# A change to a kernel

A Trainium2 kernel in Tile. Each change is traced through the code before it is run; then its result is given, and at the end why.

## The inputs

From the reference program:

~~~python
kernel_name = 'mk_decoder_preln_d2_seqx_r4_004f61'
~~~

The reference program's inputs, by name, type and shape:

~~~text
x: float32 [32, 100, 256]
ctx_768: float32 [32, 361, 192]
mask_BxS2_bk0: bool [32, 361]
mask_1x1xSxS2_bk0: bool [1, 1, 100, 361]
L0_attn_w_qkv: float32 [256, 768]
L0_attn_w_proj: float32 [256, 256]
L0_xattn_ln_x_g: float32 [192]
L0_xattn_ln_x_b: float32 [192]
L0_xattn_ln_l_g: float32 [256]
L0_xattn_ln_l_b: float32 [256]
L0_xattn_qn_g: float32 [64]
L0_xattn_kn_g: float32 [64]
L0_xattn_Wq: float32 [256, 256]
L0_xattn_Wkv: float32 [512, 192]
L0_xattn_Wlkv: float32 [512, 256]
L0_xattn_Wo: float32 [256, 256]
L0_xattn_bo: float32 [256]
L0_ffn_in_proj_w: float32 [768, 256]
L0_ffn_in_proj_b: float32 [768]
L0_ffn_out_proj_w: float32 [256, 256]
L0_ffn_out_proj_b: float32 [256]
L0_ffn_gate_w: float32 [8, 256]
L0_ffn_gate_b: float32 [8]
L0_ffn_expert_w: float32 [8, 256, 256]
L0_ffn_expert_b: float32 [8, 256]
L0_ffn_ln1_w: float32 [256]
L0_ffn_ln1_b: float32 [256]
L0_ffn_ln2_w: float32 [256]
L0_ffn_ln2_b: float32 [256]
L1_attn_wq: float32 [256, 256]
L1_attn_bq: float32 [256]
L1_attn_wk: float32 [256, 256]
L1_attn_bk: float32 [256]
L1_attn_wv: float32 [256, 256]
L1_attn_bv: float32 [256]
L1_attn_wo: float32 [256, 256]
L1_attn_bo: float32 [256]
L1_attn_w1: float32 [16, 256]
L1_attn_b1: float32 [256]
L1_attn_w2: float32 [256, 16]
L1_attn_b2: float32 [16]
L1_attn_hadamard: float32 [8, 8]
L1_attn_rot: float32 [16, 8, 3]
L1_xattn_ln_gamma: float32 [256]
L1_xattn_ln_beta: float32 [256]
L1_xattn_Wq: float32 [256, 1024]
L1_xattn_Wkv: float32 [192, 2048]
L1_xattn_Wo: float32 [1024, 256]
L1_xattn_bo: float32 [256]
L1_ffn_shared_w1: float32 [1024, 256]
L1_ffn_shared_w2: float32 [256, 1024]
L1_ffn_experts_w1: float32 [8, 1024, 256]
L1_ffn_experts_w2: float32 [8, 256, 1024]
L1_ffn_gate_w: float32 [8, 256]
~~~

## The kernel

This version passes the check below. Parts that the changes do not touch are left out, as marked.

~~~python
from contextlib import ExitStack
import numpy as np
import concourse.bass as bass
import concourse.tile as tile
from concourse import mybir
from concourse.masks import make_identity
from concourse._compat import with_exitstack
F32 = mybir.dt.float32
U8 = mybir.dt.uint8
U32 = mybir.dt.uint32
I32 = mybir.dt.int32
AF = mybir.ActivationFunctionType
ALU = mybir.AluOpType
AX = mybir.AxisListType
P = 128
B, T, D = 32, 100, 256
S2, DC = 361, 192
G = 4
NG = B // G
GT = G * T
H = 16
XH = 4
E = 8
HID = 1024
NTOK = B * T
NCH = NTOK // 128
# ... lines 27 to 31 left out
CCH = [(0, 128), (128, 128), (256, 105)]
# ... lines 33 to 37 left out
COLS = [
    ("x0_xg", 2), ("x0_xb", 2), ("x0_lg", 2), ("x0_lb", 2), ("x0_qg", 1), ("x0_kg", 1),
# ... lines 40 to 43 left out
    at, out = 0, {}
# ... lines 45 to 49 left out
COL_AT, N_COLS = places(COLS)
@with_exitstack
def kernel_body(ctx: ExitStack, tc: tile.TileContext, io: dict, out: bass.AP):
    nc = tc.nc
    const = ctx.enter_context(tc.tile_pool(name="const", bufs=1))
    small = ctx.enter_context(tc.tile_pool(name="small", bufs=3))
    dram = ctx.enter_context(tc.tile_pool(name="dram", bufs=1, space=bass.MemoryType.DRAM))
    psum = {}
    def share_psum(**bufs):
        for name in list(psum)[::-1]:
            psum.pop(name)[0].__exit__(None, None, None)
        for name, n in bufs.items():
            cm = tc.tile_pool(name=name, bufs=n, space=bass.MemoryType.PSUM)
            psum[name] = cm, cm.__enter__()
    share_psum(sc=2, mm=3, po=1)
    def sc_tile():
        return psum["sc"][1].tile([P, 2, 512], F32, tag="sc", name="sc")
    def mm_tile():
        return psum["mm"][1].tile([P, 512], F32, tag="mm", name="mm")
    def po_tile():
        return psum["po"][1].tile([P, 512], F32, tag="po", name="po")
    ident = const.tile([P, P], F32, name="ident")
    make_identity(nc, ident)
    neghalf = const.tile([P, G], F32, name="neghalf")
    nc.gpsimd.memset(neghalf, -0.5)
    half = const.tile([P, 8], F32, name="half")
    nc.gpsimd.memset(half, 0.5)
# ... lines 77 to 83 left out
    def row(name, n=T):
        a, b = ROW_AT[name]
        return rows[:n, a:b]
    def col(name, i=0, n=P):
        a, _ = COL_AT[name]
        return cols[:n, a + i : a + i + 1]
    def bc(ap, axis, n):
        ap = ap.unsqueeze(axis)
        shape = list(ap.shape)
        shape[axis] = n
        return ap.to_broadcast(shape)
    turn = [0]
    def evac(dst, src):
# ... lines 97 to 99 left out
        else:
            nc.scalar.copy(dst, src)
    def evac_affine(dst, src, scale=None, bias=None):
        turn[0] += 1
        if turn[0] % 2 == 0:
            nc.scalar.activation(
                dst, src, AF.Identity, bias=0.0 if bias is None else bias,
                scale=1.0 if scale is None else scale,
            )
        elif scale is None:
            nc.vector.tensor_scalar(dst, src, bias, None, ALU.add)
        elif bias is None:
            nc.vector.tensor_scalar(dst, src, scale, None, ALU.mult)
        else:
            nc.vector.tensor_scalar(dst, src, scale, bias, ALU.mult, ALU.add)
    def stats(src, n, np_=T, twice=False, tag=""):
        st = small.tile([P, G, 6], F32, tag="st", name="st")
        mv = norms.tile([P, G, 2], F32, tag="mv" + tag, name="mv")
        va = small.tile([P, G], F32, tag="va", name="va")
# ... lines 119 to 139 left out
    def transposed(dst, src, gain=None, bias=None, tiles=None):
        if tiles is None:
            ps = sc_tile()
            ps = [ps[:, 0, :], ps[:, 1, :]]
        else:
            ps = [tiles() for _ in range(2)]
        for c in range(2):
            for i in range(G):
                nc.tensor.transpose(
                    ps[c][:, i * T : (i + 1) * T], src[:, i, c * P : (c + 1) * P], ident[:T, :T]
                )
        for c in range(2):
            if gain is None:
                evac(dst[:, c, :], ps[c][:, :GT])
            else:
                evac_affine(dst[:, c, :], ps[c][:, :GT], col(gain, c), col(bias, c))
# ... lines 156 to 159 left out
    def in_order(more=mybir.EngineType.Pool):
# ... lines 161 to 166 left out
    def load_x(g):
        nc.sync.dma_start(xs[g], io["x"][g * G : (g + 1) * G].rearrange("b t d -> t b d"))
# ... lines 169 to 174 left out
    def close_weights(n):
        wt_open.pop(n).__exit__(None, None, None)
    def weight(pool, name, k, n, p=P):
        t = pool.tile([p, k // p, n], F32, tag=name, name=name)
        nc.sync.dma_start(t, io[name].rearrange("(c p) n -> p c n", p=p))
        return t
    def plain(pool, name, shape):
        t = pool.tile(shape, F32, tag=name, name=name)
        nc.sync.dma_start(t, io[name])
# ... lines 184 to 186 left out
    nc.scalar.dma_start(causal, io["causal"])
    a0_w = weight(w0, "a0_w", D, 768)
    nc.scalar.dma_start(cols, io["cols"])
    nc.scalar.dma_start(rows, io["rows"].to_broadcast([P, N_ROWS]))
# ... lines 191 to 193 left out
    def heads_attention(pool, w, wo, bias, norm, turn, res, fill):
        qTs, kTs, vas, sms, exs, eTs, backs, oTs, turned_ = {}, {}, {}, {}, {}, {}, {}, {}, {}
        def queries_or_keys(g, m):
            if m == 0:
                qTs[g] = pool.tile([P, 2, 2, GT], F32, tag="qT", name="qT")
                kTs[g] = pool.tile([P, 2, GT], F32, tag="kT", name="kT")
# ... lines 200 to 205 left out
            if m < 2:
                for e, keep in enumerate((col("even"), col("odd"))):
                    dst = qTs[g][:, e, c, :]
                    if e == 0:
                        nc.scalar.activation(
                            dst, ps[:, :GT], AF.Identity, scale=keep,
                            bias=0.0 if bias is None else qbias[:, c : c + 1],
                        )
                    elif bias is None:
                        nc.vector.tensor_scalar(dst, ps[:, :GT], keep, None, ALU.mult)
                    else:
                        nc.vector.tensor_scalar(
                            dst, ps[:, :GT], col(bias[0], c), keep, ALU.add, ALU.mult
                        )
            elif bias is None:
                nc.scalar.copy(kTs[g][:, c, :], ps[:, :GT])
            else:
                nc.scalar.activation(
                    kTs[g][:, c, :], ps[:, :GT], AF.Identity, bias=col(bias[1], c)
                )
        if bias is not None:
            qbias = pool.tile([P, 2], F32, name="qbias", bufs=1)
            for c in range(2):
                nc.vector.tensor_tensor(
                    qbias[:, c : c + 1], col(bias[0], c), col("even"), ALU.mult
                )
        def values(s):
# ... lines 233 to 243 left out
            if bias is None:
                nc.scalar.copy(v3[:, :, 0:16], p3)
            else:
                nc.vector.tensor_tensor(
                    v3[:, :, 0:16], p3, row(bias[2]).rearrange("p (h d) -> p h d", d=16), ALU.add
                )
            vas[s] = va
        def scores(s):
            g, i = s // G, s % G
            tok = slice(i * T, (i + 1) * T)
            both = [sc_tile() for _ in range(2)]
            for j in range(4):
                for r in range(4):
                    p0, c, e = 32 * r, j // 2, j % 2
                    nc.tensor.matmul(
                        both[r // 2][:T, r % 2, j * T : (j + 1) * T],
                        qTs[g][p0 : p0 + 32, e, c, tok], kTs[g][p0 : p0 + 32, c, tok],
                        start=True, stop=True,
                    )
            return both
        def masked(s, hf, ps):
            sm = pool.tile([T, 8, T], F32, tag="s", name="s", bufs=3)
            nc.vector.tensor_tensor(
                sm.rearrange("p (r j) k -> p r j k", r=2),
                ps[:T, :, :GT].rearrange("p r (j k) -> p r j k", k=T),
                bc(bc(causal, 1, 4), 1, 2), ALU.add,
            )
            sms[s, hf] = sm
        def lowered(s, hf):
            sm = sms[s, hf]
            nmx = small.tile([T, 8], F32, tag="nmx", name="nmx")
            nc.vector.tensor_reduce(nmx, sm, AX.X, ALU.max, negate=True)
            nc.gpsimd.tensor_tensor(sm, sm, bc(nmx, 2, T), ALU.add)
        def exponentials(s, hf):
            ex = pool.tile([T, 8, T], F32, tag="ex", name="ex", bufs=4)
            nc.scalar.activation(ex, sms.pop((s, hf)), AF.Exp, scale=0.25)
            exs[s, hf] = ex
        def turn_weights(s):
            for r in range(4):
                pt = mm_tile()
                for j in range(4):
                    nc.tensor.transpose(
                        pt[:T, j * T : (j + 1) * T], exs[s, r // 2][:, 4 * (r % 2) + j, :],
                        ident[:T, :T],
# ... lines 288 to 290 left out
                if r == 2:
                    nc.vector.tensor_copy(dst, pt[:T, :GT])
                else:
                    nc.scalar.copy(dst, pt[:T, :GT])
                eTs[s, r] = eT
            exs.pop((s, 0)), exs.pop((s, 1))
        def sums(s):
            po = po_tile()
            for r in range(4):
                for j in range(4):
                    h0 = (8 * (j // 2) + 2 * r + j % 2) * 17
                    nc.tensor.matmul(
                        po[32 * j : 32 * j + 32, r * T : (r + 1) * T], vas[s][:, h0 : h0 + 32],
                        eTs[s, r][:, j, :], start=True, stop=True, tile_position=(0, 32 * j),
                    )
            back = pool.tile([P, GT], F32, tag="back", name="back")
            nc.scalar.copy(back, po[:, :GT])
            backs[s] = back
            vas.pop(s)
        def divided(s):
            pt = mm_tile()
            for r in range(4):
                nc.tensor.transpose(
                    pt[:T, r * P : (r + 1) * P], backs[s][:, r * T : (r + 1) * T], ident
                )
            p3 = pt[:T, :].rearrange("p (h d) -> p h d", d=32)
            rc = small.tile([T, H], F32, tag="rc", name="rc")
            nc.vector.reciprocal(rc, p3[:, :, 16])
            o = pool.tile([T, H, 16], F32, tag="o", name="o")
            nc.vector.tensor_tensor(o, p3[:, :, 0:16], bc(rc, 2, 16), ALU.mult)
            backs[s] = o
        def turn_sums(s):
            pt = mm_tile()
            for c in range(2):
                nc.tensor.transpose(
                    pt[:, c * T : (c + 1) * T],
                    backs[s][:, 8 * c : 8 * c + 8, :].rearrange("p h d -> p (h d)"),
                    ident[:T, :T],
                )
            oT = pool.tile([P, 2, T], F32, tag="oT", name="oT")
            nc.scalar.copy(oT.rearrange("p c t -> p (c t)"), pt[:, : 2 * T])
            oTs[s] = oT
            backs.pop(s)
        def output(s):
            oT = oTs.pop(s)
# ... lines 336 to 338 left out
        with in_order():
# ... lines 340 to 345 left out
            ps = scores(0)
            for hf in range(2):
                masked(0, hf, ps[hf])
                lowered(0, hf)
                exponentials(0, hf)
            for part in range(3):
                norm(1, part)
            for s in range(B + 1 + fill.steps):
                g, i = s // G + 1, s % G
                more = s + 1 < B
                if more:
                    ps = scores(s + 1)
# ... lines 358 to 368 left out
                if 1 <= s <= B:
                    divided(s - 1)
                if more:
                    masked(s + 1, 1, ps[1])
                if s < B:
                    turn_weights(s)
                fill(s, 1)
                if more:
                    lowered(s + 1, 1)
                    values(s + 1)
                if 1 <= s <= B:
                    turn_sums(s - 1)
                if more:
                    exponentials(s + 1, 0)
                if s < B:
                    sums(s)
                fill(s, 2)
                if 1 <= s <= B:
                    output(s - 1)
                if more:
                    exponentials(s + 1, 1)
                if i == 3 and g + 1 < NG:
                    norm(g + 1, 2)
                fill(s, 3)
    w1 = open_weights(1)
    x0_wa = w1.tile([P, 512], F32, name="x0_wa")
    nc.sync.dma_start(x0_wa, io["x0_wkv"][0:P])
    x0_wb = w1.tile([P, D], F32, name="x0_wb")
    for e in range(2):
        nc.sync.dma_start(x0_wb[64 * e : 64 * e + 64], io["x0_wkv"][P:DC, e * D : (e + 1) * D])
    x0_wl = weight(w1, "x0_wl", D, 768)
    x0_wo = weight(w1, "x0_wo", D, D)
    with tc.tile_pool(name="a0", bufs=2) as pool:
        xns = {}
        def norm(g, part):
            if part == 0:
                xns[g] = stats(xs[g], G, tag="n")
            elif part == 1:
                xn = pool.tile([T, G, D], F32, tag="xn", name="xn")
                centered(xn, xs[g], G, xns[g])
                xns[g] = xn
        def turn_group(g):
            xT = pool.tile([P, 2, GT], F32, tag="xT", name="xT", bufs=3)
            transposed(xT, xns.pop(g), tiles=mm_tile)
            return xT, xT
        def res(s, ps):
            xi = xs[s // G][:, s % G, :]
            nc.vector.tensor_tensor(xi, xi, ps, ALU.add)
        def fill(s, part):
            pass
        fill.steps = 0
        heads_attention(pool, a0_w, a0_wo, None, norm, turn_group, res, fill)
    close_weights(0)
    w2 = open_weights(2)
    f0_w = weight(w2, "f0_w", D, 768)
    f0_wo = weight(w2, "f0_wo", D, D)
    f0_wg = weight(w2, "f0_wg", D, E)
    f0_we = weight(w2, "f0_we", D, E * D)
    f0_eb = plain(w2, "f0_eb", [E, D])
# ... lines 428 to 433 stand in the diff
            cb = fixed.tile([P, 3, DC], F32, tag=f"cb{n}", name=f"cb{n}")
            nc.gpsimd.memset(cb[96:128, 2, :], 0.0)
            cbuf.append(cb)
            mb = fixed.tile([T, NK], F32, tag=f"mb{n}", name=f"mb{n}")
            nc.gpsimd.memset(mb[:, S2:], 0.0)
            mbuf.append(mb)
        for n in range(3):
            kb = fixed.tile([P, 5, D], F32, tag=f"kb{n}", name=f"kb{n}")
            nc.gpsimd.memset(kb[96:128, 2:5, :], 0.0)
            kbuf.append(kb)
        gains = fixed.tile([P, 1], F32, name="gains")
        nc.vector.tensor_scalar(gains, col("x0_qg"), col("x0_kg"), -0.125, ALU.mult, ALU.mult)
        def latents(g, part):
            if part == 0:
                lns[g] = stats(xs[g], G, twice=True, tag="l")
            else:
                ln = pool.tile([T, G, D], F32, tag="ln", name="ln", bufs=1)
                centered(ln, xs[g], G, lns[g])
                lns[g] = ln
        def latents_turned(ln):
            lnT = pool.tile([P, 2, GT], F32, tag="lnT", name="lnT")
            transposed(lnT, ln, "x0_lg", "x0_lb", tiles=mm_tile)
            return lnT
        cbs, cns, cTs, kbs, kns, vbs, kTs, exs, eTs, oTs = {}, {}, {}, {}, {}, {}, {}, {}, {}, {}
        def context(b):
            cb = cbuf[b % 2]
            nc.sync.dma_start(
                cb[:, 0:2, :], io["ctx"][b, 0:256].rearrange("(c p) d -> p c d", p=P)
            )
            nc.sync.dma_start(cb[:105, 2, :], io["ctx"][b, 256:S2])
            cbs[b] = cb
        def context_normed(b, part):
            if part == 0:
                cns[b] = stats(cbs[b], 3, P, tag="c")
            else:
# ... lines 469 to 534 stand in the diff
            project(
                ps[:T, :], [lnT[:, c, tok] for c in range(2)],
                [x0_wl[:, c, 0:512] for c in range(2)],
            )
            nc.scalar.copy(kb[:T, 3:5, :].rearrange("p k d -> p (k d)"), ps[:T, :])
            ps = mm_tile()
            project(
                ps[:T, :D], [lnT[:, c, tok] for c in range(2)],
# ... lines 543 to 550 stand in the diff
            nc.vector.tensor_reduce(
                ss, kns[b].rearrange("p k (h d) -> p (k h) d", d=64), AX.X, ALU.add
            )
            rt = small.tile([P, 5 * XH], F32, tag="rt", name="rt")
            nc.gpsimd.tensor_tensor(
                rt, ss, half[:, 0:1].to_broadcast([P, 5 * XH]), ALU.pow
            )
            kns[b] = rt
        def keys_normed(b):
            rn = small.tile([P, 5 * XH], F32, tag="rn", name="rn")
            nc.vector.tensor_scalar(rn, kns[b], 0.125, 1e-8, ALU.mult, ALU.max)
            nc.vector.reciprocal(rn, rn)
            kn_ = pool.tile([P, 5, D], F32, tag="kn", name="kn")
            nc.gpsimd.tensor_tensor(
                kn_.rearrange("p k (h d) -> p (k h) d", d=64),
                kbs.pop(b).rearrange("p k (h d) -> p (k h) d", d=64), bc(rn, 2, 64), ALU.mult,
            )
            kns[b] = kn_
        def keys_turned(b, c):
            if c == 0:
                kTs[b] = [
                    pool.tile([P, 2, NK], F32, tag="kT", name="kT"),
                    pool.tile([P, 2, T], F32, tag="qT", name="qT"),
                ]
            kT, qT = kTs[b]
            kn_ = kns[b]
            pt = mm_tile()
            for k, (k0, kn) in enumerate(kch):
                nc.tensor.transpose(
                    pt[:, k0 : k0 + kn], kn_[:kn, k, c * P : (c + 1) * P], ident[:kn, :kn]
                )
            if c == 0:
                nc.scalar.copy(kT[:, c, :], pt[:, :NK])
                return
            nc.vector.tensor_copy(kT[:, c, :], pt[:, :NK])
            pt = mm_tile()
            for c in range(2):
                nc.tensor.transpose(
                    pt[:, c * T : (c + 1) * T], kn_[:T, 4, c * P : (c + 1) * P], ident[:T, :T]
                )
            nc.vector.tensor_scalar(
# ... lines 592 to 616 stand in the diff
                nc.vector.tensor_tensor_reduce(
                    s[:, e, :], ps[:T, e, :NK], mbuf[b % 2], 1.0, 3.4e38, ALU.add, ALU.min,
                    nmx[:, e : e + 1],
                )
                nc.scalar.activation(
# ... lines 622 to 634 stand in the diff
                eTs[b] = pool.tile([P, 4, XH, T], F32, tag="eT", name="eT", bufs=1)
            k0, kn = kch[k]
            pt = mm_tile()
            for h in range(XH):
                nc.tensor.transpose(
                    pt[:kn, h * T : (h + 1) * T], ex[:, h, k0 : k0 + kn], ident[:T, :T]
                )
            dst = eTs[b][:kn, k].rearrange("p h t -> p (h t)")
            if k == 1:
                nc.vector.tensor_copy(dst, pt[:kn, : XH * T])
            else:
                nc.scalar.copy(dst, pt[:kn, : XH * T])
# ... lines 647 to 653 stand in the diff
                        h = 2 * c + e
                        nc.tensor.matmul(
                            po[64 * e : 64 * e + 64, c * T : (c + 1) * T],
# ... lines 657 to 662 stand in the diff
        def output(b):
            oT = oTs.pop(b)
            ps = mm_tile()
            project(
                ps[:T, :D], [oT[:, c, :] for c in range(2)],
                [x0_wo[:, c, :] for c in range(2)],
            )
            xi = xs[b // G][:, b % G, :]
            nc.vector.tensor_tensor(xi, xi, ps[:T, :D], ALU.add)
            nc.gpsimd.tensor_tensor(xi, xi, row("x0_bo"), ALU.add)
        lns, lnTs = {}, {}
        def at(b, f, *args):
            if 0 <= b < B:
                f(b, *args)
        with in_order():
            for b in range(2):
                context(b)
            context_normed(0, 0)
            latents(0, 0)
            context_normed(0, 1)
            latents(0, 1)
            context_normed(1, 0)
# ... lines 685 to 716 stand in the diff
        idf = small.tile([P, G, 2], F32, tag="idf", name="idf")
        hot = small.tile([P, 2, G, 8], F32, tag="hot", name="hot")
        for i in range(n):
            nc.vector.max(top[:np_, i, :], val[:, i, :])
            nc.vector.max_index(idx[:np_, i, :], top[:np_, i, :], val[:, i, :])
        nc.vector.tensor_copy(idf[:np_, :n, :], idx[:np_, :n, 0:2])
        for k in range(2):
            nc.vector.tensor_tensor(
                hot[:np_, k, :n, :], bc(iota8[:np_], 1, n),
                idf[:np_, :n, k : k + 1].to_broadcast([np_, n, 8]), ALU.is_equal,
            )
        return top, hot
    close_weights(1)
    w3 = open_weights(3)
    a1_w = weight(w3, "a1_w", D, 768)
    a1_wo = weight(w3, "a1_wo", D, D)
    a1_w1 = w3.tile([P, 2, D], F32, name="a1_w1")
    nc.gpsimd.memset(a1_w1, 0.0)
    for r in range(4):
        for e in range(2):
            p0 = 32 * r + 16 * e
            nc.sync.dma_start(a1_w1[p0 : p0 + 16, e, :], io["a1_w1"])
# ... lines 739 to 746 left out
    with tc.tile_pool(name="f0", bufs=2) as pool:
        xls = {}
        xrs = {}
        def norm(g, part):
# ... lines 751 to 753 left out
            if part == 1:
# ... lines 755 to 759 left out
                nc.gpsimd.tensor_tensor(xr, xl, bc(rope[:, 0, :], 1, G), ALU.mult)
            xl, (xr, xw) = xls[g], xrs[g]
            xl2 = xl.rearrange("p g (d two) -> p g d two", two=2)
            xw2 = xw.rearrange("p g (d two) -> p g d two", two=2)
            sn2 = rope[:, 1, :].rearrange("p (d two) -> p d two", two=2)
            e = part - 1
            nc.gpsimd.tensor_tensor(
                xw2[:, :, :, e], xl2[:, :, :, 1 - e], bc(sn2[:, :, e], 1, G), ALU.mult
# ... lines 768 to 770 left out
        def turn_group(g):
            xrT = pool.tile([P, 2, GT], F32, tag="xrT", name="xrT")
            transposed(xrT, xrs.pop(g)[0], tiles=mm_tile)
# ... lines 774 to 781 left out
        def rows_of(g, part):
            xl = xls[g]
            if part == 0:
                nc.gpsimd.tensor_tensor(xl, xl, bc(row("f0_bo"), 1, G), ALU.add)
            elif part == 1:
                parts[g] = stats(xl, G, tag="r")
            else:
                x1 = pool.tile([T, G, D], F32, tag="x1", name="x1")
                centered(x1, xl, G, parts[g])
                nc.gpsimd.tensor_tensor(x1, x1, bc(row("f0_ln1w"), 1, G), ALU.mult)
                nc.gpsimd.tensor_tensor(x1, x1, bc(row("f0_ln1b"), 1, G), ALU.add)
                x1s[g] = x1
                xls.pop(g)
        def gating(g, part):
            if part == 0:
# ... lines 797 to 805 left out
                lg = small.tile([T, G, E], F32, tag="lg", name="lg")
                nc.vector.tensor_tensor(
                    lg, pg[:T, : G * E].rearrange("p (g e) -> p g e", e=E),
                    bc(row("f0_gb"), 1, G), ALU.add,
                )
                nmx = small.tile([T, G], F32, tag="nmg", name="nmg")
                nc.vector.tensor_reduce(nmx, lg, AX.X, ALU.max, negate=True)
                nc.vector.tensor_tensor(lg, lg, bc(nmx, 2, E), ALU.add)
# ... lines 814 to 816 left out
            lg = parts.pop(g)
            sm = small.tile([T, G], F32, tag="smg", name="smg")
            nc.vector.tensor_reduce(sm, lg, AX.X, ALU.add)
            nc.vector.reciprocal(sm, sm)
            gt = small.tile([T, G, E], F32, tag="gt", name="gt")
            nc.vector.tensor_tensor(gt, lg, bc(sm, 2, E), ALU.mult)
            _, hot = top2(pool, gt, G, row("iota", P))
            wt = small.tile([T, G, E], F32, tag="wt", name="wt")
# ... lines 825 to 827 left out
        def gates_turned(g):
            wt = wts[g][0]
            pw = mm_tile()
            for i in range(G):
                nc.tensor.matmul(
                    pw[:E, i * T : (i + 1) * T], wt[:, i, :], ident[:T, :T],
                    start=True, stop=True,
                )
            wtT = small.tile([E, GT], F32, tag="wtT", name="wtT", bufs=2)
# ... lines 837 to 860 left out
        def end(g, part):
# ... lines 862 to 865 left out
            centered(yo, x1s.pop(g), G, parts.pop((g, "end")))
            nc.gpsimd.tensor_tensor(yo, yo, bc(row("f0_ln2w"), 1, G), ALU.mult)
            nc.gpsimd.tensor_tensor(yo, yo, bc(row("f0_ln2b"), 1, G), ALU.add)
# ... lines 869 to 893 left out
    nc.sync.dma_start(x1_wa, io["x1_wkv"][0:P])
    x1_wbk = w4.tile([P, 4, P], F32, name="x1_wbk")
    x1_wbv = w4.tile([P, 1024], F32, name="x1_wbv")
    for e in range(2):
        half = slice(64 * e, 64 * e + 64)
        nc.sync.dma_start(
            x1_wbk[half],
            io["x1_wkv"][P:DC, 0:1024].rearrange("p (m e n) -> e p m n", e=2, n=P)[e],
        )
        nc.sync.dma_start(x1_wbv[half], io["x1_wkv"][P:DC, 1024:2048])
    x1_wo = weight(w4, "x1_wo", 1024, D)
    share_psum(sc=3, mm=2)
    with tc.tile_pool(name="a1", bufs=2) as pool, tc.tile_pool(name="a1p", bufs=1) as fixed:
        cs = fixed.tile([P, 2, 16], F32, name="cs")
        for k, shift in enumerate((np.pi / 2, 0.0)):
# ... lines 909 to 928 left out
        ps = mm_tile()
# ... lines 930 to 933 left out
        def project_group(g, part):
# ... lines 935 to 940 left out
            elif part < 4:
# ... lines 942 to 945 left out
                for i in range(G):
                    nc.tensor.transpose(
                        ps[:, i * T : (i + 1) * T], xns[g][:, i, c * P : (c + 1) * P],
                        ident[:T, :T],
                    )
                nc.vector.tensor_copy(xTs[g][:, c, :], ps[:, :GT])
            elif part < 8:
# ... lines 953 to 960 left out
                nc.vector.tensor_scalar(
                    qks[g][:, m // 2, m % 2, :], ps[:, :GT],
                    col(("a1_bq", "a1_bk")[m // 2], m % 2), None, ALU.add,
# ... lines 964 to 970 left out
            elif part == 9:
# ... lines 972 to 980 left out
                for c in range(2):
                    nc.vector.tensor_scalar(
                        vm[:, c, :], ps[:, c * G : (c + 1) * G], 1.0 / T, col("a1_bv", c),
# ... lines 984 to 986 left out
                nc.gpsimd.tensor_tensor(own, bc(vm, 3, 32), bc(a1_sel, 2, G), ALU.mult)
                vms[g] = own
            else:
                own = vms.pop(g)
# ... lines 991 to 998 left out
        def first(g, m, i):
            e, o = i % 2, i // 2
            both = [sc_tile() for _ in range(2)]
            for r in range(4):
                p0 = 32 * r
                nc.tensor.matmul(
                    both[r // 2][:, r % 2, :GT], a1_w1[p0 : p0 + 32, e, o * P : (o + 1) * P],
                    qks[g][p0 : p0 + 32, m // 2, m % 2, :], start=True, stop=True,
                )
            for r2 in range(2):
                h1 = pool.tile([P, 2, GT], F32, tag="h1", name="h1", bufs=10)
                nc.scalar.activation(h1, both[r2][:, :, :GT], AF.Tanh, bias=col("a1_b1", o))
                h1s[g, m, e, o, r2] = h1
        def second(g, m, i):
# ... lines 1013 to 1015 left out
            po = pos_[g, m, r2]
            for r in range(2):
                for e in range(2):
                    p0 = 32 * (2 * r + e)
                    nc.tensor.matmul(
                        po[p0 : p0 + 32, :GT], w2h[:, o, :], h1s.pop((g, m, e, o, r2))[:, r, :]
                        if r == 1 else h1s[g, m, e, o, r2][:, r, :],
                        start=(o == 0), stop=(o == 1), tile_position=(0, p0),
# ... lines 1024 to 1026 left out
            if r2 == 0 and m % 2 == 0:
                sqs[g, m // 2] = pool.tile([P, 4, GT], F32, tag="sq", name="sq")
            y = pool.tile([P, GT], F32, tag="y", name="y")
            nc.vector.tensor_scalar(y, pos_.pop((g, m, r2))[:, :GT], b2h, None, ALU.add)
            if g >= 2:
                squares(g, m, r2, y)
            ys[g, m, r2] = y
        def squares(g, m, r2, y):
            nc.vector.tensor_tensor(sqs[g, m // 2][:, 2 * (m % 2) + r2, :], y, y, ALU.mult)
        def rotated(g, m, r2):
            y = ys.pop((g, m, r2))
# ... lines 1038 to 1043 left out
            for i in range(G):
                n = q * 4 + 2 * g + i // 2
                tok = slice(i * T, (i + 1) * T)
                other = slice((i ^ 1) * T, ((i ^ 1) + 1) * T)
# ... lines 1048 to 1053 left out
            squares(g, m, r2, z)
        def head_sums(g, k):
            sq = sqs.pop((g, k))
            ps = mm_tile()
            for q in range(4):
                for i in range(G):
                    nc.tensor.matmul(
                        ps[32 * i : 32 * i + 32, :T], a1_sum[:, q, :],
                        sq[:, q, i * T : (i + 1) * T], start=(q == 0), stop=(q == 3),
                        tile_position=(0, 32 * i),
# ... lines 1064 to 1066 left out
        def attend(g, part):
            if part == 0:
                qq, pk = sums_.pop((g, 0)), sums_.pop((g, 1))
# ... lines 1070 to 1079 left out
                nc.vector.reciprocal(ratio, s)
                nc.vector.tensor_tensor(ratio, ratio, s, ALU.mult)
                one = pool.tile([P, T], F32, tag="one", name="one")
# ... lines 1083 to 1089 left out
            ps = sc_tile()
            for i in range(2):
                p0 = 32 * (i0 + i)
                nc.tensor.matmul(
                    ps[:T, i, :D], one[p0 : p0 + 16, :], mo[p0 : p0 + 16, :],
                    start=True, stop=True, tile_position=(p0, 0),
# ... lines 1096 to 1098 left out
            if part == 2:
                nc.gpsimd.tensor_tensor(xs[g], xs[g], bc(row("a1_bo"), 1, G), ALU.add)
                sums_.pop(g), mos.pop(g)
# ... lines 1102 to 1125 left out
    share_psum(sc=2, mm=4)
    close_weights(3)
    w5 = open_weights(5)
    def load_expert(e):
        w1 = w5.tile([P, 2, HID], F32, tag="w1", name="w1")
        nc.scalar.dma_start(w1, io["f1_w1"][e].rearrange("(c p) n -> p c n", p=P))
        w2 = w5.tile([P, 8, D], F32, tag="w2", name="w2")
        nc.scalar.dma_start(w2, io["f1_w2"][e].rearrange("(c p) n -> p c n", p=P))
        return w1, w2
# ... lines 1135 to 1140 left out
    nc.scalar.dma_start(wg, io["f1_wg"].rearrange("(c p) n -> p c n", p=P))
    pos = w5.tile([T, 2, B], U32, name="pos1")
    base = w5.tile([P, E], F32, name="base1")
    nc.vector.tensor_scalar(base, row("iota", P), float(RG), None, ALU.mult)
    before = w5.tile([T, 2, P], F32, name="before")
# ... lines 1146 to 1151 left out
    def gating(pool, g, part):
        own = slice(g * G, (g + 1) * G)
# ... lines 1154 to 1160 left out
        elif part == 2:
            gT = pool.tile([P, 2, GT], F32, tag="lnT", name="gT", bufs=1)
            transposed(gT, xs[g], tiles=mm_tile)
            gated[g] = gT
        elif part == 3:
# ... lines 1166 to 1172 left out
            lg = small.tile([T, G, E], F32, tag="lg", name="lg")
            nc.vector.tensor_copy(lg, pg[:T, : G * E].rearrange("p (g e) -> p g e", e=E))
            top, hots = top2(pool, lg, G, row("iota", P))
            df = small.tile([T, G], F32, tag="df", name="df")
# ... lines 1177 to 1191 left out
        elif part == 4:
            df, hots, hs, hc, hh = gated[g]
            g0 = small.tile([T, G], F32, tag="g0", name="g0")
            nc.vector.tensor_scalar_add(g0, df, 1.0)
            nc.vector.reciprocal(g0, g0)
            g1 = small.tile([T, G], F32, tag="g1", name="g1")
            nc.vector.tensor_tensor(g1, df, g0, ALU.mult)
            gates = xrows[g][:, :, D : D + E]
            nc.vector.tensor_tensor(gates, hots[:T, 0], bc(g0, 2, E), ALU.mult)
            nc.vector.tensor_tensor(hots[:T, 1], hots[:T, 1], bc(g1, 2, E), ALU.mult)
            nc.vector.tensor_tensor(gates, gates, hots[:T, 1], ALU.add)
        else:
            df, hots, hs, hc, hh = gated.pop(g)
# ... lines 1205 to 1217 left out
            at = w5.tile([T, G, E], F32, tag="at", name="at", bufs=2)
            nc.vector.tensor_tensor(
                at, pl[:T, :n].rearrange("p (i e) -> p i e", e=E), bc(base[:T], 1, G), ALU.add
# ... lines 1221 to 1233 left out
    with tc.tile_pool(name="x1", bufs=2) as pool, tc.tile_pool(name="x1p", bufs=1) as fixed:
        m8 = fixed.tile([T, S2], U8, name="m8")
        nc.sync.dma_start(m8, io["m1"])
        def context(b):
            cT = pool.tile([P, 2, S2], F32, tag="cT", name="cT", bufs=3)
            nc.sync.dma_start(cT[:, 0, :], io["ctxT"][b, 0:P])
            for e in range(2):
                nc.sync.dma_start(cT[64 * e : 64 * e + 64, 1, :], io["ctxT"][b, P:DC])
            return cT
        cTs = {b: context(b) for b in range(2)}
        mb = fixed.tile([T, S2], F32, name="mb1")
        nc.gpsimd.tensor_scalar(mb, m8, -BIG, BIG, ALU.mult, ALU.add)
        m32 = fixed.tile([T, S2], F32, name="m32")
        nc.gpsimd.tensor_copy(m32, m8)
        some = fixed.tile([T, 2], F32, name="some")
        nc.vector.tensor_reduce(some[:, 0:1], m32, AX.X, ALU.max)
        nc.vector.reciprocal(some[:, 1:2], some[:, 0:1])
# ... lines 1251 to 1259 left out
        def turned(ln):
            lnT = pool.tile([P, 2, GT], F32, tag="lnT", name="lnT", bufs=1)
            transposed(lnT, ln, "x1_g", "x1_b", tiles=mm_tile)
            return lnT
        def queries(qT, lnT, m):
            ps = mm_tile()
            project(
                ps[:, :GT], [x1_wq[:, k, m * P : (m + 1) * P] for k in range(2)],
                [lnT[:, k, :] for k in range(2)],
# ... lines 1269 to 1272 left out
        def keys(u, part):
            b, q4 = u // 4, u % 4
            cT = cTs[b]
            if part == 0:
                kTs[u] = [mm_tile() for _ in range(2)]
                for c in range(2):
                    m = 2 * q4 + c
                    nc.tensor.matmul(
                        kTs[u][c][:, :S2], x1_wa[:, m * P : (m + 1) * P], cT[:, 0, :],
# ... lines 1282 to 1284 left out
            ps = kTs[u]
            for c in range(2):
                half = slice(64 * c, 64 * c + 64)
                nc.tensor.matmul(
                    ps[c][:, :S2], x1_wbk[half, q4, :], cT[half, 1, :], start=False, stop=True
                )
            kT = kTs[u] = pool.tile([P, 2, S2], F32, tag="kT", name="kT")
            nc.scalar.copy(kT[:, 0, :], ps[0][:, :S2])
            nc.vector.tensor_copy(kT[:, 1, :], ps[1][:, :S2])
        def values(u, last, part):
            b, v0 = u // 4, 512 * (u % 4 // 2)
            cT, vb = cTs[b], vbs[u // 2]
            if last:
                k0, kn = CCH[2]
                parts = [(slice(k0, k0 + kn), kn, v0 + 256 * e, 256) for e in range(2)]
            else:
                parts = [(slice(k0, k0 + kn), kn, v0, 512) for k0, kn in CCH[:2]]
            if part == 0:
                held[u] = [mm_tile() for _ in range(2)]
            ps = held[u]
            for e, (at, kn, c0, n) in enumerate(parts):
                half = slice(64 * e, 64 * e + 64)
                if part == 0:
                    nc.tensor.matmul(
                        ps[e][:kn, :n], cT[:, 0, at], x1_wa[:, 1024 + c0 : 1024 + c0 + n],
                        start=True, stop=False,
                    )
                else:
                    nc.tensor.matmul(
                        ps[e][:kn, :n], cT[half, 1, at], x1_wbv[half, c0 : c0 + n],
# ... lines 1315 to 1318 left out
            if last:
                nc.scalar.copy(vb[2][:kn, :n], ps[0][:kn, :n])
                nc.vector.tensor_copy(vb[3][:kn, :n], ps[1][:kn, :n])
            else:
                nc.scalar.copy(vb[0], ps[0])
                nc.vector.tensor_copy(vb[1], ps[1])
        def scores(u, c):
# ... lines 1326 to 1345 left out
        def exponentials(u, c, e):
            (ex, sm), (s, nmx) = exs[u], lowered[u, c]
            nc.scalar.activation(
                ex[:, 2 * c + e, :], s[:, e, :], AF.Exp, bias=nmx[:, e : e + 1], scale=-1.0,
                accum_out=sm[:, 2 * c + e : 2 * c + e + 1],
            )
        def divided(u):
            ex, sm = exs[u]
            rc = small.tile([T, 4], F32, tag="rc4", name="rc4")
            nc.vector.reciprocal(rc, sm)
            nc.gpsimd.tensor_tensor(ex, ex, bc(rc, 2, S2), ALU.mult)
        def turn_weights(ex):
            eT = pool.tile([P, 3, 4, T], F32, tag="eT", name="eT", bufs=1)
            for k, (k0, kn) in enumerate(CCH):
                pt = mm_tile()
# ... lines 1361 to 1370 left out
        def sums(u, eT, vb, oT):
            q4, v0 = u % 4, 256 * (u % 2)
            po = mm_tile()
# ... lines 1374 to 1420 left out
        def weight_tiles():
            return (
                pool.tile([T, 4, S2], F32, tag="ex", name="ex", bufs=3),
                small.tile([T, 4], F32, tag="sm4", name="sm4"),
# ... lines 1425 to 1431 left out
        qTs, kTs, vbs, exs, oTs, held, lns, lowered = {}, {}, {}, {}, {}, {}, {}, {}
# ... lines 1433 to 1451 left out
        def turn_of(n):
# ... lines 1453 to 1482 left out
            if n >= 0:
                if n % 16 == 0:
                    oTs[n // 16] = pool.tile([P, 8, GT], F32, tag="oT", name="oT", bufs=1)
# ... lines 1486 to 1532 left out
    def first_matrix(t):
        e = nc.sync.value_load(number[0:1, t : t + 1], min_val=0, max_val=E - 1)
        w1 = blocks.tile([P, 2, HID], F32, tag="w1b", name="w1b", bufs=4)
# ... lines 1536 to 1541 left out
        at = nc.sync.value_load(rows_at[0:1, t : t + 1], min_val=0, max_val=E * RG)
# ... lines 1543 to 1552 left out
    with tc.tile_pool(name="f1s", bufs=2, side="right") as pool, in_order(SP):
# ... lines 1554 to 1557 left out
        def rows_of(n):
            cn = min(4, NCH - 4 * n)
# ... lines 1560 to 1565 left out
        def rows_turned(n):
            cn = min(4, NCH - 4 * n)
            xn = xns_.pop(n)
            xT = pool.tile([P, 2, 512], F32, tag="xT", name="xT")
            for c in range(2):
                pt = mm_tile()
# ... lines 1572 to 1714 left out
    with tc.tile_pool(name="f1u", bufs=2, side="right") as pool, in_order(SP):
        xgTs, hgTs, experts_ = {}, {}, {}
        def turned(t):
            pt = mm_tile()
# ... lines 1719 to 1726 left out
        def first(t):
            w1, xT = w1_of.pop(t), xgTs.pop(t)
# ... lines 1729 to 1740 left out
        def second(t):
            e, hT, xg = experts_.pop(t), hgTs.pop(t), xgs.pop(t)
            po = mm_tile()
# ... lines 1744 to 1786 left out
def _layout(a):
# ... lines 1788 to 1796 left out
    row = {
        "x0_bo": a["L0_xattn_bo"], "f0_bv": a["L0_ffn_in_proj_b"][512:],
        "f0_bo": a["L0_ffn_out_proj_b"], "f0_ln1w": a["L0_ffn_ln1_w"],
        "f0_ln1b": a["L0_ffn_ln1_b"], "f0_ln2w": a["L0_ffn_ln2_w"], "f0_ln2b": a["L0_ffn_ln2_b"],
        "f0_gb": a["L0_ffn_gate_b"], "a1_bo": a["L1_attn_bo"],
        "iota": np.arange(8, dtype=f),
    }
    col = {
# ... lines 1805 to 1862 left out
def kernel(**inputs):
# ... lines 1864 to 1866 left out
    arrays, io = {}, {}
    for name, v in _layout({k: np.asarray(v) for k, v in inputs.items()}).items():
        v = np.ascontiguousarray(v)
        arrays[f"in_{name}"] = v
        io[name] = nc.dram_tensor(
# ... lines 1872 to 1878 left out
~~~

## The check

Each version is built for the chip and then run in the instruction-level simulator with its race detector on. The run must end, and the outputs must be finite and agree with the reference within bounds. A version can fail by a data race, a semaphore race, a deadlock, NaN or inf, wrong values, a read of memory that it has not written, or a refusal by the build. The simulator fills memory that was never written with NaN and refuses most reads of bytes that still belong to an earlier tile. Tile gives a tile its slot at its first write; tiles of one tag take their slots in the order in which the code first writes them, while other ready work may be reordered; a deadlock over slots is found when the kernel is built.

## Change 1, to the kernel above

~~~diff
--- before.py
+++ after.py
@@ -428,6 +428,7 @@
     rope = plain(w2, "rope", [T, 2, D])
     kch = CCH + [(S2, T)]
     NK = S2 + T
+    share_psum(sc=2, mm=4)
     with tc.tile_pool(name="x0", bufs=2) as pool, tc.tile_pool(name="x0p", bufs=1) as fixed:
         cbuf, kbuf, mbuf = [], [], []
         for n in range(2):
@@ -469,66 +470,61 @@
                 cn = pool.tile([P, 3, DC], F32, tag="cn", name="cn")
                 centered(cn, cbs.pop(b), 3, cns[b], P)
                 cns[b] = cn
-        def context_turned(b):
-            cn = cns.pop(b)
-            cT = pool.tile([P, 2, S2], F32, tag="cT", name="cT")
-            for c in range(2):
-                pt = mm_tile()
-                for k, (k0, kn) in enumerate(CCH):
-                    if c == 0:
-                        nc.tensor.transpose(
-                            pt[:, k0 : k0 + kn], cn[:kn, k, 0:P], ident[:kn, :kn]
-                        )
-                        continue
-                    for e in range(2):
-                        nc.tensor.matmul(
-                            pt[64 * e : 64 * e + 64, k0 : k0 + kn], cn[:kn, k, P:DC],
-                            ident[:kn, :kn], start=True, stop=True, tile_position=(0, 64 * e),
-                        )
-                nc.scalar.activation(
-                    cT[:, c, :], pt[:, :S2], AF.Identity, bias=col("x0_xb", c),
-                    scale=col("x0_xg", c),
-                )
-            cTs[b] = cT
-        def keys_values(b):
+        def context_turned(b, c):
+            if c == 0:
+                cTs[b] = pool.tile([P, 2, S2], F32, tag="cT", name="cT")
+            cn, cT = cns[b], cTs[b]
+            pt = mm_tile()
+            for k, (k0, kn) in enumerate(CCH):
+                if c == 0:
+                    nc.tensor.transpose(pt[:, k0 : k0 + kn], cn[:kn, k, 0:P], ident[:kn, :kn])
+                    continue
+                for e in range(2):
+                    nc.tensor.matmul(
+                        pt[64 * e : 64 * e + 64, k0 : k0 + kn], cn[:kn, k, P:DC],
+                        ident[:kn, :kn], start=True, stop=True, tile_position=(0, 64 * e),
+                    )
+            gain, bias = col("x0_xg", c), col("x0_xb", c)
+            if c == 0:
+                return lambda: nc.scalar.activation(
+                    cT[:, 0, :], pt[:, :S2], AF.Identity, bias=bias, scale=gain
+                )
+            cns.pop(b)
+            return lambda: nc.vector.tensor_scalar(
+                cT[:, 1, :], pt[:, :S2], gain, bias, ALU.mult, ALU.add
+            )
+        kvs = {}
+        def keys_values(b, part):
             cT = cTs[b]
+            if part == 0:
+                kvs[b] = [mm_tile() for _ in range(3)]
+            for k, (k0, kn) in enumerate(CCH):
+                if part == 0:
+                    nc.tensor.matmul(
+                        kvs[b][k][:kn, :], cT[:, 0, k0 : k0 + kn], x0_wa, start=True, stop=False
+                    )
+            if part == 0:
+                return
+            ps = kvs.pop(b)
+            done = [0, 0, 0]
+            for k, e in ((0, 0), (1, 1), (2, 0), (0, 1), (1, 0), (2, 1)):
+                k0, kn = CCH[k]
+                half = slice(64 * e, 64 * e + 64)
+                done[k] += 1
+                nc.tensor.matmul(
+                    ps[k][:kn, e * D : (e + 1) * D], cT[half, 1, k0 : k0 + kn], x0_wb[half],
+                    start=False, stop=done[k] == 2,
+                )
+            kb, vb = kbs[b], vbs[b]
+            cTs.pop(b)
+            for k, copy in enumerate((nc.scalar.copy, nc.vector.tensor_copy, nc.scalar.copy)):
+                kn = CCH[k][1]
+                copy(kb[:kn, k, :], ps[k][:kn, :D])
+                copy(vb[:kn, k, :], ps[k][:kn, D:])
+        def own_keys_values(b):
+            lnT = lnTs[b // G]
             kb = kbs[b] = kbuf[b % 3]
             vb = vbs[b] = pool.tile([P, 4, D], F32, tag="vb", name="vb", bufs=4)
-            ps = [mm_tile() for _ in range(2)]
-            at = [slice(k0, k0 + kn) for k0, kn in CCH[:2]]
-            for k in range(2):
-                for j in range(2):
-                    nc.tensor.matmul(
-                        ps[j][:, k * D : (k + 1) * D], cT[:, 0, at[k]],
-                        x0_wa[:, j * D : (j + 1) * D], start=True, stop=False,
-                    )
-                for j in range(2):
-                    half = slice(64 * j, 64 * j + 64)
-                    nc.tensor.matmul(
-                        ps[j][:, k * D : (k + 1) * D], cT[half, 1, at[k]], x0_wb[half],
-                        start=False, stop=True,
-                    )
-            nc.scalar.copy(kb[:, 0:2, :].rearrange("p k d -> p (k d)"), ps[0])
-            nc.vector.tensor_copy(vb[:, 0:2, :].rearrange("p k d -> p (k d)"), ps[1])
-        def keys_values_last(b):
-            cT, kb, vb = cTs.pop(b), kbs[b], vbs[b]
-            k0, kn = CCH[2]
-            at = slice(k0, k0 + kn)
-            ps = [mm_tile() for _ in range(2)]
-            for j in range(2):
-                nc.tensor.matmul(
-                    ps[j][:kn, :D], cT[:, 0, at], x0_wa[:, j * D : (j + 1) * D],
-                    start=True, stop=False,
-                )
-            for j in range(2):
-                half = slice(64 * j, 64 * j + 64)
-                nc.tensor.matmul(
-                    ps[j][:kn, :D], cT[half, 1, at], x0_wb[half], start=False, stop=True
-                )
-            nc.scalar.copy(kb[:kn, 2, :], ps[0][:kn, :D])
-            nc.vector.tensor_copy(vb[:kn, 2, :], ps[1][:kn, :D])
-        def own_keys_values(b):
-            kb, vb, lnT = kbs[b], vbs[b], lnTs[b // G]
             i = b % G
             tok = slice(i * T, (i + 1) * T)
             ps = mm_tile()
@@ -543,8 +539,9 @@
                 [x0_wl[:, c, 512:768] for c in range(2)],
             )
             nc.vector.tensor_copy(vb[:T, 3, :], ps[:T, :D])
+        def squares(b):
             sq = pool.tile([P, 5, D], F32, tag="sq", name="sq", bufs=1)
-            nc.scalar.activation(sq, kb, AF.Square)
+            nc.scalar.activation(sq, kbs[b], AF.Square)
             kns[b] = sq
         def roots(b):
             ss = small.tile([P, 5 * XH], F32, tag="ss", name="ss")
@@ -592,25 +589,34 @@
                 qT.rearrange("p c t -> p (c t)"), pt[:, : 2 * T], gains, None, ALU.mult
             )
             kns.pop(b)
-        def mask(b):
-            m8 = pool.tile([T, S2], U8, tag="m8", name="m8")
-            nc.sync.dma_start(m8, io["m0"][b : b + 1].to_broadcast([T, S2]))
+        m8s = {}
+        def mask(b, part):
+            if part == 0:
+                m8s[b] = pool.tile([T, S2], U8, tag="m8", name="m8")
+                nc.sync.dma_start(m8s[b], io["m0"][b : b + 1].to_broadcast([T, S2]))
+                return
+            m8 = m8s.pop(b)
             nc.gpsimd.tensor_scalar(mbuf[b % 2][:, :S2], m8, -BIG, BIG, ALU.mult, ALU.add)
+        scs = {}
         def scores(b, c):
-            if c == 0:
-                exs[b] = (
-                    pool.tile([T, XH, NK], F32, tag="ex", name="ex"),
-                    small.tile([T, XH], F32, tag="sm4", name="sm4"),
-                )
-            ex, sm = exs[b]
             kT, qT = kTs[b]
-            ps = sc_tile()
+            ps = scs[b, c] = sc_tile()
             for e in range(2):
                 p0 = 64 * e
                 nc.tensor.matmul(
                     ps[:T, e, :NK], qT[p0 : p0 + 64, c, :], kT[p0 : p0 + 64, c, :],
                     start=True, stop=True,
                 )
+            if c == 1:
+                kTs.pop(b)
+        def exponentials(b, c):
+            if c == 0:
+                exs[b] = (
+                    pool.tile([T, XH, NK], F32, tag="ex", name="ex"),
+                    small.tile([T, XH], F32, tag="sm4", name="sm4"),
+                )
+            ex, sm = exs[b]
+            ps = scs.pop((b, c))
             s = pool.tile([T, 2, NK], F32, tag="s", name="s")
             nmx = small.tile([T, 2], F32, tag="nmx", name="nmx")
             for e in range(2):
@@ -622,13 +628,12 @@
                     ex[:, 2 * c + e, :], s[:, e, :], AF.Exp, bias=nmx[:, e : e + 1], scale=-1.0,
                     accum_out=sm[:, 2 * c + e : 2 * c + e + 1],
                 )
-            if c == 1:
-                kTs.pop(b)
-        def divided(b):
+        def divided(b, c):
             ex, sm = exs[b]
-            rc = small.tile([T, XH], F32, tag="rc4", name="rc4")
-            nc.vector.reciprocal(rc, sm)
-            nc.gpsimd.tensor_tensor(ex, ex, bc(rc, 2, NK), ALU.mult)
+            two = slice(2 * c, 2 * c + 2)
+            rc = small.tile([T, 2], F32, tag="rc2", name="rc2")
+            nc.vector.reciprocal(rc, sm[:, two])
+            nc.gpsimd.tensor_tensor(ex[:, two], ex[:, two], bc(rc, 2, NK), ALU.mult)
         def turn_weights(b, k):
             ex = exs[b][0]
             if k == 0:
@@ -647,7 +652,7 @@
         def sums(b):
             eT, vb = eTs.pop(b), vbs.pop(b)
             exs.pop(b)
-            po = po_tile()
+            po = mm_tile()
             for c in range(2):
                 for k, (k0, kn) in enumerate(kch):
                     for e in range(2):
@@ -657,6 +662,9 @@
                             vb[:kn, k, h * 64 : (h + 1) * 64], eT[:kn, k, h, :],
                             start=(k == 0), stop=(k == 3), tile_position=(0, 64 * e),
                         )
+            oTs[b] = po
+        def sums_out(b):
+            po = oTs[b]
             oT = pool.tile([P, 2, T], F32, tag="oT", name="oT")
             nc.scalar.copy(oT.rearrange("p c t -> p (c t)"), po[:, : 2 * T])
             oTs[b] = oT
@@ -685,32 +693,41 @@
             lnTs[0] = latents_turned(lns.pop(0))
             for n in range(-4, B + 1):
                 at(n + 6, context)
-                at(n + 2, mask)
-                at(n + 1, scores, 0)
+                at(n + 2, mask, 0)
+                at(n + 2, squares)
+                at(n + 1, keys_turned, 0)
+                at(n, divided, 1)
+                at(n + 1, keys_turned, 1)
+                at(n - 1, output)
+                at(n + 3, own_keys_values)
+                at(n + 2, roots)
+                at(n + 5, context_normed, 1)
+                for k in range(4):
+                    at(n, turn_weights, k)
                 at(n + 2, keys_normed)
-                at(n + 3, keys_values)
-                at(n + 1, scores, 1)
-                at(n + 3, keys_values_last)
-                at(n + 5, context_normed, 1)
-                at(n + 3, own_keys_values)
-                at(n + 1, divided)
-                for k in range(2):
-                    at(n, turn_weights, k)
-                at(n + 3, roots)
-                for k in range(2, 4):
-                    at(n, turn_weights, k)
-                at(n + 6, context_normed, 0)
-                for c in range(2):
-                    at(n + 2, keys_turned, c)
+                at(n + 2, mask, 1)
+                if 0 <= n + 4 < B:
+                    context_turned(n + 4, 0)()
                 g = (n + 5) // G
                 if (n + 5) % G >= 2 and g + 1 < NG:
                     latents(g + 1, (n + 5) % G - 2)
-                at(n - 1, output)
-                at(n + 4, context_turned)
                 g = (n + 4) // G + 1
                 if (n + 4) % G == 3 and g < NG:
                     lnTs[g] = latents_turned(lns.pop(g))
+                at(n + 3, keys_values, 0)
+                at(n + 6, context_normed, 0)
+                at(n + 3, keys_values, 1)
+                for c in range(2):
+                    at(n + 1, scores, c)
                 at(n, sums)
+                out_ = context_turned(n + 4, 1) if 0 <= n + 4 < B else None
+                at(n + 1, exponentials, 0)
+                at(n, sums_out)
+                at(n + 1, exponentials, 1)
+                if out_:
+                    out_()
+                at(n + 1, divided, 0)
+    share_psum(sc=2, mm=3, po=1)
     def top2(pool, val, n, iota8, np_=T):
         top = small.tile([P, G, 8], F32, tag="top", name="top")
         idx = small.tile([P, G, 8], U32, tag="idx", name="idx")
~~~

### Trace

1. The hunks in order.
- `share_psum(sc=2, mm=4)` before pool `x0`: `po` goes, `mm` gets 4 slots.
- `context_turned(b, c)` is split by `c` and returns its evacuation as a closure; `c == 1` moves to VectorE.
- `keys_values(b, part)` uses three `mm` tiles, one per `CCH` chunk, key and value side by side; `keys_values_last` goes; `kbs`, `vbs` move to `own_keys_values`.
- `squares` is split off (tag `sq`, bufs 1).
- `mask` is split into DMA and conversion; `scores` is split from `exponentials` (tags `sc`, `ex`, `sm4`).
- `divided(b, c)` works on two heads, tag `rc2`.
- `sums` takes `mm_tile()`; `sums_out` evacuates later.
- The loop is reordered; `share_psum(sc=2, mm=3, po=1)` follows it.

2. PSUM space. An `sc` tile `[P, 2, 512]` fp32 is 2 banks; 2×2 + 4×1 = 8 banks of 8. After the loop 4 + 3 + 1 = 8, so `po_tile()` exists again for the next `heads_attention`.

3. Dictionary timing. For batch b: `context_normed` 0 at n=b−6, 1 at n=b−5; `context_turned` both parts at b−4; `own_keys_values` then `keys_values` at b−3, which finds `kbs[b]`, `vbs[b]` set and `cT[:, 1]` written by `out_()` one trip earlier. `squares`, `roots`, `keys_normed`, both `mask` parts at b−2, in that order. `keys_turned`, `scores`, `exponentials`, `divided` 0 at b−1; `divided` 1, `turn_weights`, `sums`, `sums_out` at b; `output` at b+1. First trip n=−4: the prologue supplied `context_normed(0, 1)` and `(1, 0)`. Last: `output(31)` at n=32, inside `range(-4, B + 1)`. `lnTs[1]` is made at n=−1 (`(n + 4) % G == 3`) and read from n=1. Every key precedes its reader.

4. Does `mm` deadlock at 4 slots? One middle trip writes: `keys_turned` 3 tiles, `output` 1, `own_keys_values` 2, `turn_weights` 4, `context_turned` 0 one, each evacuated at once; `latents_turned` 2 together; `keys_values` 3 together, freed by the copies in part 1. Between the parts stands `context_normed(n+6, 0)`, whose `stats` body is partly left out; it is given no PSUM tile. Then `po` and the `c == 1` `pt` are both held, 2 of 4, released by `sums_out` and `out_()` in the same trip. The peak is 3. `sc`: two tiles written by `scores`, both read by `exponentials` in the same trip.

5. SBUF tags. `cT` bufs 2: cT(n+4) is written while cT(n+3) awaits `keys_values`, two live. `vb` bufs 4: vb(n+3) is written while n, n+1, n+2 live, four. `ex` bufs 2: ex(n+1) is first written after `turn_weights(n)`. `kT`/`qT`, `m8`, `sq`: one live each; `kn`: kn(n+1) is read before kn(n+2) is written. `cn`: cn(n+5) with cn(n+4), two. `oT`(n) is read by `output` in trip n+1. `kbuf[b % 3]`: written at b−3, last read at b−2, rewritten at n=b. `mbuf[b % 2]`: `mask(n+2, 1)` overwrites the buffer last read by `exponentials(n)` in trip n−1, and `exponentials(n+1)` reads the other one. `cbuf[(n+6) % 2]` was last read by `context_normed(n+4, 1)` in trip n−1. No slot or buffer is overrun.

6. Accumulation bits in `keys_values`. Part 0 writes `kvs[b][k][:kn, :]`, 512 columns, `start=True`, one group per bank; `x0_wa` is `[P, 512]`, key columns then value columns. Part 1 adds rows `P:DC` with `x0_wb[half]`, which holds columns `e * D : (e + 1) * D`, onto the same columns with `start=False`; the bits are set. `cT[half, 1]` holds the 64 channels twice. The arithmetic matches the old form, and for k=2 `kb[:105, 2]`, `vb[:105, 2]` are written as before, with `kb[96:128, 2:5]` memset.

7. Row tiles in part 1. The operands `cT[half, 1, ...]` and `x0_wb[half]` start at partition 0 for e=0 and 64 for e=1, so K=64 and two row tiles. The six matmuls:
 1: `ps[0]`, rows 0–63, columns 0:256
 2: `ps[1]`, rows 64–127
 3: `ps[2]`, rows 0–63
 4: `ps[0]`, rows 64–127, columns 256:512
 5: `ps[1]`, rows 0–63
 6: `ps[2]`, rows 64–127
Each bank now takes writes from both row tiles, on the same partitions `[:kn]`. The old code put half j only into `ps[j]`.

8. What orders 1 against 4, 2 against 5, 3 against 6? The Trainium skill, "PSUM — Partial Sum Buffer", states that different row tiles may not access one bank at the same time, that software must synchronise them, and that two such writes of one tiling mode into one bank × quadrant raise the collision error; disjoint columns do not help. Tile gives two TensorE instructions queue order only, which does not cover row tiles. No instruction of another engine touches `ps[k]` between the six; the copies come after, so no semaphore wait that covers matmul 1 lies between 1 and 4. The Trainium skill, "TensorE: Matmul & The Clock Gate", states that matmuls start and end in program order but that those in distinct row groups run concurrently. Could the spacing close it? Matmul 3 shares rows with 1 and 4 follows 3, so 1 has likely finished streaming on the chip; that rests on timing, and the page promises end order, not that 1 has drained before 4 starts. Two writes to one bank from different row tiles remain with nothing ordering them, first at n=−3, b=0.

9. Other row-tile and bank uses. `scores` keeps row tile e in bank `ps[:T, e]`. `sums` uses column tiles `(0, 64 * e)`; group c=0 ends at k=3 before c=1 starts, so its data stands. `ps[1]` is read only by VectorE, `ps[0]` and `ps[2]` only by ScalarE.

10. `divided(b, c)` reads `sm[:, two]` after `exponentials(b, c)` wrote those columns through `accum_out`; `rc` is `[T, 2]`, broadcast to `[T, 2, NK]`, all in SBUF for GpSimd. `divided(n, 1)` precedes `turn_weights(n)`. `half` inside `keys_values` is local, so `roots` still reads the tile. The `tensor_scalar` has one PSUM input and two fp32 pointer scalars, which is legal.

11. Weighing. Space, slots, names and arithmetic close. The one open place is step 8: `ps[k][:kn, e * D : (e + 1) * D]` written from rows 0–63 and 64–127 into one bank without a wait, in every batch. The three-apart spacing leaves a real chance that queue order suffices, but no line closes it. The forecast is a PSUM bank conflict reported as a data race.

Verdict before the run: it fails with a data race (chance of passing: 35 in 100).

### Result

The version failed with a data race.

~~~text
PsumBankConflict: PSUM bank conflict (core 0): PE WRITE(mm_4062) and the earlier PE WRITE(mm_4062) both use PSUM bank 7, partitions 0-31, and nothing orders them: the earlier instruction is PE instruction #2012 and engine PE is only synchronized with PE instructions through #2008. PSUM collision: two Tensor Engine matmuls from different row tiles (stationary operands at SBUF partitions 0 and 64, tiling mode 64x128) write the same PSUM bank quadrant (partitions 0-127 and 0-127) without ordering. The PE array runs different row tiles of one tiling mode concurrently; on trn2 this is NRT error 1004 (PSUM_COLLISION) at 4 or more fp32 columns per matmul and silently wrong sums at 1-2 columns.
Prior Instruction I-4080 :  PE Matmult wait:S[DMAHW7_49]>=32 out=[dt.float32@mm_4062_set:[[512, 128], [1, 256]]] in=[dt.float32@x0_wb_124_set:[[256, 64], [1, 256]], dt.float32@cT_4001_set+361:[[722, 64], [1, 128]]] start_tensor_calc=False stop_tensor_calc=False tile_size=(64, 128) tile_position=(0, 0) 
Current Instruction I-4083 :  PE Matmult out=[dt.float32@mm_4062_set+256:[[512, 128], [1, 256]]] in=[dt.float32@x0_wb_124_set+16384:[[256, 64], [1, 256]], dt.float32@cT_4001_set+46569:[[722, 64], [1, 128]]] start_tensor_calc=False stop_tensor_calc=True tile_size=(64, 128) tile_position=(64, 0)  update:S[PE_49]+=7
~~~

## Trying a fix

Step 8 found this. Instructions #2012 (I-4080) and I-4083 are its matmuls 1 and 4: `mm_4062` is `ps[0]`, columns 0 and 256, row tiles (0, 0) and (64, 0), with PE synchronized only through #2008. Each `ps[k]` must take one row tile.

~~~diff
--- before.py
+++ after.py
@@ -394,7 +394,7 @@
     x0_wa = w1.tile([P, 512], F32, name="x0_wa")
     nc.sync.dma_start(x0_wa, io["x0_wkv"][0:P])
-    x0_wb = w1.tile([P, D], F32, name="x0_wb")
+    x0_wb = w1.tile([P, 512], F32, name="x0_wb")
     for e in range(2):
-        nc.sync.dma_start(x0_wb[64 * e : 64 * e + 64], io["x0_wkv"][P:DC, e * D : (e + 1) * D])
+        nc.sync.dma_start(x0_wb[64 * e : 64 * e + 64], io["x0_wkv"][P:DC])
     x0_wl = weight(w1, "x0_wl", D, 768)
     x0_wo = weight(w1, "x0_wo", D, D)
@@ -507,12 +507,10 @@
                 return
             ps = kvs.pop(b)
-            done = [0, 0, 0]
-            for k, e in ((0, 0), (1, 1), (2, 0), (0, 1), (1, 0), (2, 1)):
+            for k, e in ((0, 0), (1, 1), (2, 0)):
                 k0, kn = CCH[k]
                 half = slice(64 * e, 64 * e + 64)
-                done[k] += 1
                 nc.tensor.matmul(
-                    ps[k][:kn, e * D : (e + 1) * D], cT[half, 1, k0 : k0 + kn], x0_wb[half],
-                    start=False, stop=done[k] == 2,
+                    ps[k][:kn, :], cT[half, 1, k0 : k0 + kn], x0_wb[half],
+                    start=False, stop=True,
                 )
             kb, vb = kbs[b], vbs[b]
~~~

Both halves of `x0_wb` now hold all 512 columns, so one matmul finishes each chunk and every bank sees a single row tile in part 1. The sums are unchanged, and `mm` still peaks at three tiles. The new cost is 1 KiB per partition in `w1`; the printed tiles of the `x0` phase leave some room, but left-out ones could take it. A fault hidden later in the reordered loop is the other risk. Passing is likely. Chance of passing: 84 in 100.

The patched version passed the check.

The run confirms that the patched version builds, that the extra 1 KiB fits, and that no later fault shows; it was not run on a chip. The room for left-out tiles, which the forecast left open, is settled by the build. The patch cures the fault and keeps the three tiles and the split into parts. It gives up the smaller `x0_wb` and the spread of one chunk over two row tiles. "Each `ps[k]` must take one row tile" is too strong: a wait between the two row tiles would also order them.

## Why change 1 failed

The deciding rule is in the Trainium skill, "PSUM — Partial Sum Buffer": different row tiles of one tiling mode may not write one bank × quadrant without synchronisation, and disjoint columns do not help. Before the change, half j went only into `ps[j]`, which kept the row tiles in separate banks.

The hazard is real on a chip: overlapping writes of 256 columns raise error 1004. Whether the two matmuls in between prevent overlap is not run.

The trace in hindsight. The forecast was right, by the right cause; steps 7 and 8 decided it. One detail is false: step 3 lists both `mask` parts after `keys_normed` "in that order", but `at(n + 2, mask, 0)` stands before `squares`; only part 1 comes last. This does not bear on the result. The result settles the doubt of steps 8 and 11: three-apart spacing in queue order does not count as ordering for the check; its effect on the chip is not run. Step 4 rested on the left-out body of `stats`, and the left-out `centered` and `project` were taken on trust in steps 3 to 5. "First at n=−3, b=0" fits the loop, but the message prints no batch number. The patched version passed with the reordered loop and the peak of three `mm` tiles unchanged, so the check found no second fault behind the first.

To carry over. When a change regroups matmuls whose operands start at different partitions (here K of 64, row tiles 0 and 64), list for each PSUM tile which row tiles write it. Two row tiles of one tiling mode writing the same bank in the same 32-partition quadrant need a wait or an explicit drain between them, or separate banks or quadrants; disjoint columns and interleaving with other matmuls do not order them.
